# A change to a kernel

A Trainium2 kernel in Tile for eight cores. Each change is traced through the code before it is run; then its result is given, and at the end why.

## The inputs

From the reference program:

~~~python
kernel_name = 'mk_decoder_postln_d1_seqx_r4_54f300'
~~~

The reference program's inputs, by name, type and shape, before any split over the cores:

~~~text
x: bfloat16 [1, 2048, 256]
ctx_1024: bfloat16 [1, 1601, 256]
L0_attn_wq: bfloat16 [256, 256]
L0_attn_bq: bfloat16 [256]
L0_attn_wk: bfloat16 [256, 256]
L0_attn_bk: bfloat16 [256]
L0_attn_wv: bfloat16 [256, 256]
L0_attn_bv: bfloat16 [256]
L0_attn_wo: bfloat16 [256, 256]
L0_attn_bo: bfloat16 [256]
L0_xattn_learnable_matrix: bfloat16 [256, 256]
L0_ffn_shared_w1: bfloat16 [1024, 256]
L0_ffn_shared_w2: bfloat16 [256, 1024]
L0_ffn_experts_w1: bfloat16 [8, 1024, 256]
L0_ffn_experts_w2: bfloat16 [8, 256, 1024]
L0_ffn_gate_w: bfloat16 [8, 256]
~~~

## The kernel

This version passes the check below.

~~~python
from contextlib import ExitStack
import numpy as np
from concourse import mybir, bass
import ml_dtypes
BF = mybir.dt.bfloat16
F32 = mybir.dt.float32
AF = mybir.ActivationFunctionType
OP = mybir.AluOpType
PSUM = bass.MemoryType.PSUM
NKB = 16
LATE = 4
LO, HI = 1e-30, 1e34
UNITS = [[k] for k in range(8)] + [[8, 9], [10, 11, 12], [13, 14, 15]]
def input_shard_spec():
    return {}
def _mask_table():
    k = np.arange(128)[None, :, None]
    i = np.arange(16)[None, None, :]
    r = np.arange(8)[:, None, None]
    m = (k <= 8 * i + r).astype(np.float32)
    m = np.tile(m[:, :, None, :], (1, 1, 4, 1)).reshape(8, 128, 64)
    return m.astype(ml_dtypes.bfloat16)
def _limit_table():
    p = np.arange(128)[None, :, None]
    t = np.arange(2)[None, None, :]
    r = np.arange(8)[:, None, None]
    return (8 * (128 * t + p) + r).astype(np.float32)
def _const_table():
    par = (np.arange(128) % 32) // 16
    pm = np.stack([(par == 0) * 0.25, (par == 1) * 0.25], 1)
    cb = np.eye(256) - 1.0 / 256.0
    cb = cb.reshape(2, 128, 256).transpose(1, 0, 2).reshape(128, 512)
    rsc = np.where(np.arange(128) < 72, 1.0, 0.125)[:, None]
    m = np.concatenate([np.eye(128), cb, pm, rsc], 1)
    return m.astype(ml_dtypes.bfloat16)
def kernel(tc, ins, outs):
    nc = tc.nc
    V, A, PE, G, SP = nc.vector, nc.scalar, nc.tensor, nc.gpsimd, nc.sync
    ET = mybir.EngineType
    x = ins["x"]
    ctx = ins["ctx_1024"]
    masks_d = nc.inline_tensor(_mask_table(), name="masks_d")
    limit_d = nc.inline_tensor(_limit_table(), name="limit_d")
    const_d = nc.inline_tensor(_const_table(), name="const_d")
    def softmax_true_max(tc, sbt, KT, Qp, Vg, oT, ident, lim, kidx, every):
        with tc.tile_pool(name="fb", bufs=1) as fb, tc.tile_pool(name="fbs", bufs=1) as fs, \
                tc.tile_pool(name="psF", bufs=1, space=PSUM) as psF:
            on = fb.tile([128, 4, 2, 2, 2, 32], BF, name="on")
            oc = fb.tile([128, 4, 32], BF, name="oc")
            of = on[:].rearrange("p s h e t d -> p (s h e t d)")
            Qf = Qp[:].rearrange("p h e q -> p (h e q)")
            Kf = KT[:].rearrange("p h r k -> p (h r k)")
            Vf = Vg[:].rearrange("p r j (n h) -> p (r j) n h", h=16)
            G.iota(kidx[:], [[1, 2048]], base=0, channel_multiplier=0, allow_small_or_imprecise_dtypes=True)
            sm = every[:].rearrange("p t r d -> p (t r d)").bitcast(F32)
            V.memset(on[:], 0.0)
            q4, pq, ps = [hq.tile([128, 8, 256], BF, name="hT")[:].rearrange("p a b -> p (a b)") for _ in range(3)]
            q4 = q4[0:32, :].rearrange("p (s k) -> p s k", s=4)
            ps = ps[:, 0:1024].rearrange("p (k q) -> p k q", k=8)
            with tc.For_i(0, 2, head_align_engines=[]) as h:
                k4 = fs.tile([32, 4, 2048], BF, name="ks")
                for s in range(4):
                    A.dma_start(out=k4[:, s, :], in_=Kf[32 * s:32 * s + 32, bass.ds(h * 2048, 2048)])
                    A.dma_start(out=q4[:, s, :], in_=Qf[32 * s:32 * s + 32, bass.ds(h * 512, 512)])
                ks = k4[:].rearrange("p s k -> p (s k)")
                qs = q4.rearrange("p s k -> p (s k)")
                with tc.For_i(0, 4, head_align_engines=[]) as s, tc.For_i(0, 2, head_align_engines=[]) as e,                         tc.For_i(0, 2, head_align_engines=[]) as t:
                    sc = psF.tile([128, 2048], F32, name="sc")
                    for ch in range(4):
                        PE.matmul(sc[:, ch * 512:(ch + 1) * 512], qs[:, bass.ds(s * 512 + e * 256 + t * 128, 128)],
                                  ks[:, bass.ds(s * 2048 + ch * 512, 512)], start=True, stop=True)
                    V.tensor_scalar(sm, kidx[:], lim[:, bass.ds(t, 1)], -1e30, OP.is_gt, OP.mult)
                    V.tensor_tensor(sm, sm, sc[:], OP.add)
                    nm = fs.tile([128, 1], F32, name="nm")
                    V.reduce_max(nm[:], sm, axis=mybir.AxisListType.X)
                    V.tensor_scalar(nm[:], nm[:], -1.0, None, OP.mult)
                    A.activation(pq, sm, AF.Exp, bias=nm[:])
                    pa = fs.tile([128, 32], F32, name="pa")
                    V.memset(pa[:], 0.0)
                    with tc.For_i(0, 2, head_align_engines=[]) as g:
                        tq = psF.tile([128, 8, 128], BF, name="tq")
                        for kb in range(8):
                            PE.transpose(tq[:, kb, :], pq[:, bass.ds(g * 1024 + kb * 128, 128)], ident)
                        V.tensor_copy(ps[:], tq[:])
                        pv = psF.tile([128, 32], F32, name="pv")
                        for kb in range(8):
                            PE.matmul(pv[:].unsqueeze(2), ps[:, kb, :], Vf[:, bass.ds(g * 8 + kb, 1), :, bass.ds(h * 8 + s * 2 + e, 1)].rearrange("p k n h -> p (k n) h"), start=(kb == 0), stop=(kb == 7))
                        V.tensor_tensor(pa[:], pa[:], pv[:], OP.add)
                    rc = fs.tile([128, 1], F32, name="rc")
                    V.reciprocal(rc[:], pa[:, 16:17])
                    V.tensor_scalar(of[:, bass.ds(s * 256 + h * 128 + e * 64 + t * 32, 16)], pa[:, 0:16], rc[:], None, OP.mult)
            for t in range(2):
                to = psF.tile([128, 8, 128], BF, name="tq")
                for h in range(2):
                    for b in range(2):
                        for c in range(4):
                            V.tensor_copy(oc[:, c, :], on[:, 2 * b + c // 2, h, c % 2, t, :])
                        PE.transpose(to[:, 2 * h + b, :], oc[:].rearrange("p c d -> p (c d)"), ident)
                V.tensor_copy(oT[:, :, t * 128:(t + 1) * 128], to[:, 0:4, :])
    with ExitStack() as es:
        cp = es.enter_context(tc.tile_pool(name="const", bufs=1))
        wp = es.enter_context(tc.tile_pool(name="wts", bufs=1))
        sb = es.enter_context(tc.tile_pool(name="sb", bufs=1))
        xk = sb.tile([128, 2, 256], BF, name="xk")
        xl = sb.tile([128, 2, 256], BF, name="xl")
        xkT = sb.tile([128, 2, 256], BF, name="xkT")
        xlT = sb.tile([128, 2, 256], BF, name="xlT")
        Tn = sb.tile([128, 2, 256], BF, name="Tn")
        TT = sb.tile([128, 2, 2, 128], BF, name="TT")
        W1T = wp.tile([128, 2, 9, 1024], BF, name="W1T")
        W2T = wp.tile([128, 8, 9, 256], BF, name="W2T")
        mask = cp.tile([128, 64], BF, name="mask")
        cst = cp.tile([128, 643], BF, name="cst")
        ident = cst[:, 0:128]
        Cb = cst[:, 128:640].rearrange("p (c d) -> p c d", c=2)
        pm = cst[:, 640:642]
        rsc = cst[:, 642:643]
        wq = cp.tile([128, 2, 256], BF, name="wq")
        wk = cp.tile([128, 2, 256], BF, name="wk")
        wv = cp.tile([128, 2, 256], BF, name="wv")
        Lm = cp.tile([128, 2, 256], BF, name="Lm")
        bq = cp.tile([128, 2], BF, name="bq")
        bk = cp.tile([128, 2], BF, name="bk")
        bvb = cp.tile([128, 256], BF, name="bvb")
        bo = cp.tile([1, 256], BF, name="bo")
        gwT = cp.tile([128, 2, 8], BF, name="gwT")
        WoP = cp.tile([128, 4, 256], BF, name="WoP")
        avg = cp.tile([128, 128], BF, name="avg")
        WoPc = cp.tile([128, 4, 256], BF, name="WoPc")
        boc = cp.tile([1, 256], BF, name="boc")
        cs = cp.tile([128, 8], F32, name="cs")
        ones1 = cp.tile([1, 256], BF, name="ones1")
        nhalf = cp.tile([128, 2], F32, name="nhalf")
        Kl = sb.tile([128, 2, 256], BF, name="Kl")
        Vl = sb.tile([128, 2, 256], BF, name="Vl")
        Mp = sb.tile([128, 2, 256], BF, name="Mp")
        KT = sb.tile([128, 2, 8, 256], BF, name="KT")
        Vg = sb.tile([128, 8, 2, 512], BF, name="Vg")
        Mg = sb.tile([128, 8, 2, 256], BF, name="Mg")
        onr = sb.tile([128, 2, 16, 32], BF, name="onr")
        A.preload_act_table_set("gelu_and_others")
        pid = SP.partition_id()
        SP.dma_start(out=xk[:], in_=x[0, bass.ds(pid * 256, 256), :].rearrange("(t p) d -> p t d", p=128))
        xv = x[0].rearrange("(t p e) d -> e p t d", t=2, e=8)
        SP.dma_start(out=xl[:], in_=xv[bass.ds(pid, 1)].rearrange("e p t d -> (e p) t d"))
        SP.dma_start(out=Tn[:, 0, :], in_=ctx[0, bass.ds(pid * 200, 128), :])
        SP.dma_start(out=Tn[0:72, 1, :], in_=ctx[0, bass.ds(pid * 200 + 128, 72), :])
        SP.dma_start(out=Tn[72:73, 1, :], in_=ctx[0, 1600:1601, :])
        def wload(t, n):
            A.dma_start(out=t[:], in_=ins[n].rearrange("(c p) d -> p c d", p=128))
        def bload(t, n):
            G.dma_start(out=t[:], in_=ins[n].rearrange("(c p) -> p c", p=128))
        A.dma_start(out=cst[:], in_=const_d[:, :])
        wload(wk, "L0_attn_wk")
        bload(bk, "L0_attn_bk")
        wload(Lm, "L0_xattn_learnable_matrix")
        wload(wv, "L0_attn_wv")
        wload(wq, "L0_attn_wq")
        bload(bq, "L0_attn_bq")
        G.dma_start(out=bvb[:], in_=ins["L0_attn_bv"][:].partition_broadcast(128))
        wrm = cp.tile([128, 128], BF, name="wrm")
        V.memset(wrm[:], 0.5)
        onebits = float(np.array([0x3F803F80], np.uint32).view(np.float32)[0])
        Vo = Vg[:].rearrange("p r j d -> p (r j) d").bitcast(F32)
        V.memset(Vo[:, 0:8, 128:256], onebits)
        G.memset(Vo[:, 8:16, 128:256], onebits)
        lim = cp.tile([128, 2], F32, name="lim")
        kidx = cp.tile([128, 2048], F32, name="kidx")
        dum = cp.tile([128, 1], BF, name="dum")
        okm = cp.tile([128, 2, 16], BF, name="okm")
        ones_c = cp.tile([128, 1], BF, name="ones_c")
        flag = cp.tile([1, 1], mybir.dt.int32, name="flag")
        SP.dma_start(out=mask[:], in_=masks_d[bass.ds(pid, 1)].rearrange("e p f -> p (e f)"))
        V.memset(WoP[:], 0.0)
        V.memset(onr[:], 0.0)
        wo_v = ins["L0_attn_wo"].rearrange("(t c d) n -> c d t n", c=4, d=16)
        for c in range(4):
            SP.dma_start(out=WoP[32 * c:32 * c + 16, :, :], in_=wo_v[c])
        SP.dma_start(out=lim[:], in_=limit_d[bass.ds(pid, 1)].rearrange("e p f -> p (e f)"))
        SP.dma_start(out=bo[:], in_=ins["L0_attn_bo"].rearrange("(a d) -> a d", a=1))
        for c in range(2):
            SP.dma_start(out=gwT[:, c, :], in_=ins["L0_ffn_gate_w"][:, c * 128:(c + 1) * 128].rearrange("e p -> p e"))
        V.memset(ones1[:], 1.0)
        V.memset(nhalf[:], -0.5)
        V.memset(avg[:], 1.0 / 256.0)
        V.memset(ones_c[:], 1.0)
        g32 = sb.tile([128, 2, 256], F32, name="g32")
        gs = sb.tile([128, 2], F32, name="gs")
        rscf = sb.tile([128, 1], F32, name="rscf")
        V.tensor_copy(rscf[:], rsc)
        tact = sb.tile([128, 2, 256], BF, name="tact")
        Mb = cp.tile([128, 2, 256], BF, name="Mb")
        every = sb.tile([128, 2, 8, 256], BF, name="every")
        Qp = sb.tile([128, 2, 2, 256], BF, name="Qp")
        oT = sb.tile([128, 4, 256], BF, name="oT")
        hq = es.enter_context(tc.tile_pool(name="hq", bufs=6))
        sp = es.enter_context(tc.tile_pool(name="st2", bufs=2))
        psM = es.enter_context(tc.tile_pool(name="psM", bufs=1, space=PSUM))
        def pr_pre(pr, c):
            cc = slice(c * 128, (c + 1) * 128)
            o = pr[c][:, 0:256]
            for k in range(2):
                PE.matmul(o, Cb[:, k, cc], xlT[:, k, :], start=(k == 0), stop=False, skip_group_check=True)
            PE.matmul(o, boc[:, cc], ones1[:], start=False, stop=False, skip_group_check=True)
            for j in range(2):
                PE.matmul(o, WoPc[:, j, cc], oT[:, j, :], start=False, stop=False, skip_group_check=True)
        with tc.tile_pool(name="pts", bufs=6) as pts, \
                tc.tile_pool(name="psS", bufs=3, space=PSUM) as psS, \
                tc.tile_pool(name="psO", bufs=1, space=PSUM) as psO, \
                tc.manual_schedule(engines={ET.PE, ET.Activation, ET.DVE}):
            def qproj(h):
                q = psS.tile([128, 2, 512], F32, name="st")
                for c in range(2):
                    PE.matmul(q[:, 0, 0:256], wq[:, c, h * 128:(h + 1) * 128], xlT[:, c, :], start=(c == 0), stop=(c == 1))
                for e in range(2):
                    V.tensor_scalar(Qp[:, h, e, :], q[:, 0, 0:256], bq[:, h:h + 1], pm[:, e:e + 1], OP.add, OP.mult)
            def kproj(h):
                t = psS.tile([128, 2, 512], F32, name="st")
                for c in range(2):
                    PE.matmul(t[:, 0, 0:256], wk[:, c, h * 128:(h + 1) * 128], xkT[:, c, :], start=(c == 0), stop=(c == 1))
                V.tensor_scalar(Kl[:, h, :], t[:, 0, 0:256], bk[:, h:h + 1], None, OP.add)
            def vproj():
                t = psM.tile([128, 512], F32, name="pm")
                for j in range(2):
                    for c in range(2):
                        PE.matmul(t[:, j * 256:(j + 1) * 256], xkT[:, c, j * 128:(j + 1) * 128], wv[:, c, :], start=(c == 0), stop=(c == 1))
                for j in range(2):
                    V.tensor_tensor(Vl[:, j, :].rearrange("p (d h) -> p h d", h=16), t[:, j * 256:(j + 1) * 256].rearrange("p (h d) -> p h d", h=16),
                                    bvb[:].rearrange("p (h d) -> p h d", h=16), OP.add)
            n = (128, 73)
            def ttr():
                t = psS.tile([128, 2, 512], F32, name="st")
                t = t[:].bitcast(BF)
                for j in range(2):
                    for c in range(2):
                        PE.transpose(t[:, j, c * 128:c * 128 + n[j]], Tn[0:n[j], j, c * 128:(c + 1) * 128], ident[0:n[j], 0:n[j]])
                for j in range(2):
                    A.copy(TT[:, :, j, 0:n[j]], t[:, j, 0:256].rearrange("p (c k) -> p c k", c=2)[:, :, 0:n[j]])
            def tgelu():
                t = psS.tile([128, 2, 512], F32, name="st")
                for j in range(2):
                    for c in range(2):
                        PE.matmul(t[0:n[j], j, 0:256], TT[:, c, j, 0:n[j]], Lm[:, c, :], start=(c == 0), stop=(c == 1))
                for j in range(2):
                    A.activation(g32[0:n[j], j, :], t[0:n[j], j, 0:256], AF.Gelu, accum_out=gs[0:n[j], j:j + 1])
                A.preload_act_table_set("exp_and_others")
            def mpre():
                V.tensor_scalar(gs[:, 0:1], gs[:, 0:1], -1.0 / 256.0, None, OP.mult)
                V.tensor_scalar(gs[0:73, 1:2], gs[0:73, 1:2], -1.0 / 256.0, None, OP.mult)
                V.tensor_scalar(tact[:, 0, :], g32[:, 0, :], gs[:, 0:1], None, OP.add)
                V.tensor_scalar(tact[0:73, 1, :], g32[0:73, 1, :], gs[0:73, 1:2], rscf[0:73, :], OP.add, OP.mult)
            def mpart():
                t = psM.tile([128, 512], F32, name="pm")
                for c in range(2):
                    PE.matmul(t[:, c * 256:(c + 1) * 256], tact[:, 0, c * 128:(c + 1) * 128], Tn[:, 0, :], start=True, stop=False)
                    PE.matmul(t[:, c * 256:(c + 1) * 256], tact[0:73, 1, c * 128:(c + 1) * 128], Tn[0:73, 1, :], start=False, stop=True)
                V.tensor_copy(Mp[:], t[:].rearrange("p (c d) -> p c d", c=2))
            def msum(g):
                if g == 0:
                    mt.append(psM.tile([128, 512], F32, name="pm"))
                t = mt[0]
                PE.matmul(t[:], ident, Mg[:, g, :, :], start=(g == 0), stop=(g == 7))
                if g < 7:
                    return
                for c in range(2):
                    V.reduce_sum(cs[:, c:c + 1], t[:, c * 256:(c + 1) * 256], axis=mybir.AxisListType.X)
                V.tensor_scalar(cs[:, 0:2], cs[:, 0:2], -1.0 / 256.0, None, OP.mult)
                for c in range(2):
                    V.tensor_scalar(Mb[:, c, :], t[:, c * 256:(c + 1) * 256], cs[:, c:c + 1], None, OP.add)
            def center(j):
                w, o, nr = (WoP[:, j, :], WoPc[:, j, :], 128) if j < 4 else (bo[:], boc[:], 1)
                k = cs[0:nr, 2 + j:3 + j]
                V.reduce_sum(k, w, axis=mybir.AxisListType.X)
                V.tensor_scalar(k, k, -1.0 / 256.0, None, OP.mult)
                V.tensor_scalar(o, w, k, None, OP.add)
            steps = [(h, kbs) for h in range(2) for kbs in UNITS]
            NS = len(steps)
            fill = {i: [] for i in range(NS + 2)}
            def add(i, f, *a):
                fill[i].append((f, a))
            mt, prs = [], []
            for g, i in enumerate((8, 9, 11, 12, 13, 14, 15, 16)):
                add(i, msum, g)
            for j in range(5):
                add(2 + j, center, j)
            sts, pend, po = {}, {}, {}
            def S(i):
                h, kbs = steps[i]
                sts[i] = [psS.tile([128, 2, 512], F32, name="st") for _ in range(2)]
                off = 0
                for kb in kbs:
                    nq = 256 - 16 * kb
                    for s in range(4):
                        PE.matmul(sts[i][s // 2][:, s % 2, off:off + 2 * nq], KT[32 * s:32 * s + 32, h, kb // 2, (kb % 2) * 128:(kb % 2 + 1) * 128],
                                  Qp[32 * s:32 * s + 32, h, :, 16 * kb:256], start=True, stop=True, tile_position=(32 * s, 0))
                    off += 2 * nq
            def EX(i):
                h, kbs = steps[i]
                w = sum(2 * (256 - 16 * kb) for kb in kbs)
                pend[i] = []
                for p in range(2):
                    pt = pts.tile([128, 2, 512], BF, name="pt")
                    A.activation(pt[:, :, 0:w], sts[i][p][:, :, 0:w], AF.Exp)
                    o2 = 0
                    for kb in kbs:
                        nq = 256 - 16 * kb
                        v = pt[:, :, o2:o2 + 2 * nq].rearrange("p b (e q) -> p b e q", e=2)[:, :, :, 0:16]
                        V.tensor_tensor(v, v, mask[:].rearrange("p (b e q) -> p b e q", b=2, e=2), OP.mult)
                        o2 += 2 * nq
                    pend[i].append(pt)
            def PV(i):
                h, kbs = steps[i]
                if h not in po:
                    po[h] = psO.tile([128, 512], F32, name="po")
                for p in range(2):
                    pt = pend[i][p]
                    off = 0
                    for kb in kbs:
                        nq = 256 - 16 * kb
                        for c in range(4):
                            b, e = c // 2, c % 2
                            PE.matmul(po[h][32 * c:32 * c + 32, p * 256 + 16 * kb:(p + 1) * 256], Vh[:, kb, 8 * h + 4 * p + c::16],
                                      pt[:, b, off + e * nq:off + (e + 1) * nq], start=(kb == 0 and p == 0), stop=(kb == 15 and p == 1),
                                      tile_position=(0, 32 * c), skip_group_check=True)
                        off += 2 * nq
            def norm(h):
                tr = sb.tile([128, 16, 32], F32, name="tr")
                rl = sb.tile([128, 16], F32, name="rl")
                lc = sb.tile([128, 16], F32, name="lc")
                V.transpose(tr[:], po[h][:])
                V.tensor_scalar(lc[:], tr[:, :, 16], LO, HI, OP.max, OP.min)
                V.tensor_tensor(okm[:, h, :], lc[:], tr[:, :, 16], OP.is_equal)
                V.reciprocal(rl[:], tr[:, :, 16])
                V.tensor_tensor(onr[:, h, :, 0:16], tr[:, :, 0:16], rl[:].unsqueeze(2).to_broadcast([128, 16, 16]), OP.mult)
                if h == 0:
                    V.transpose(oT[:, 0:2, :], onr[:, 0, :, :])
            Vh = Vg[:].rearrange("p r j d -> p (r j) d")
            def xpose(dst, src, ev):
                t = psS.tile([128, 2, 512], F32, name="st")
                tb = t[:].bitcast(BF)[:, 0, 0:512].rearrange("p (c k) -> p c k", c=2)
                for k in range(2):
                    for c in range(2):
                        PE.transpose(tb[:, c, k * 128:(k + 1) * 128], src[:, k, c * 128:(c + 1) * 128], ident)
                ev(dst[:], tb)
            warm = psS.tile([128, 2, 512], F32, name="st")
            for _ in range(44):
                PE.matmul(warm[:, 0, 0:96], wrm[:], wrm[:, 0:96], start=True, stop=True)
            xpose(xkT, xk, V.tensor_copy)
            ttr()
            kproj(0)
            xpose(xlT, xl, A.copy)
            tgelu()
            qproj(0)
            vproj()
            kproj(1)
            qproj(1)
            with tc.collective(replica_groups=[list(range(8))], shared_outs=[KT[:], Vg[:], Mg[:]], sems=4) as cc:
                def send(i, dst, src, pat):
                    return cc.remote_dma_broadcast_einops(dst, src, remote_sem=cc.sems[i], repeat=pat)
                i0 = send(0, KT[:, 0], Kl[:, 0], "R p d -> S p R d")
                i1 = send(1, Vg[:, :, :, 0:256], Vl[:], "R p j d -> S p R j d")
                i2 = send(2, KT[:, 1], Kl[:, 1], "R p d -> S p R d")
                cc.wait_inc(cc.sems[0], i0, acquire=[KT[:, 0]])
                cc.wait_inc(cc.sems[1], i1, acquire=[Vg[:]])
                cc.wait_inc(cc.sems[2], i2, acquire=[KT[:, 1]])
                S(0)
                mpre()
                EX(0)
                S(1)
                mpart()
                i3 = send(3, Mg[:].rearrange("p r c d -> p r (c d)"), Mp[:].rearrange("p c d -> p (c d)"), "R p d -> S p R d")
                cc.wait_inc(cc.sems[3], i3, acquire=[Mg[:]])
            for e in range(9):
                s1 = ins["L0_ffn_shared_w1"][:, :] if e == 0 else ins["L0_ffn_experts_w1"][e - 1]
                s2 = ins["L0_ffn_shared_w2"][:, :] if e == 0 else ins["L0_ffn_experts_w2"][e - 1]
                SP.dma_start_transpose(out=W1T[:, :, e, :], in_=s1)
                SP.dma_start_transpose(out=W2T[:, :, e, :], in_=s2)
            for i in range(NS):
                if i > 0:
                    EX(i)
                    if i + 1 < NS:
                        S(i + 1)
                if i >= 1:
                    PV(i - 1)
                if i - 1 == 10:
                    norm(0)
                if i == NS - 1:
                    A.preload_act_table_set("silu_and_others")
                for f, a in fill[i]:
                    f(*a)
            PV(NS - 1)
            norm(1)
            pr = [psM.tile([128, 512], F32, name="pm")]
            pr_pre(pr, 0)
            fl = psS.tile([128, 2, 512], F32, name="st")[:, 0, :]
            PE.matmul(fl[0:1, 0:32], ones_c[:], okm[:].rearrange("p h j -> p (h j)"), start=True, stop=True)
            with nc.allow_low_precision(reason="counts up to 4096 are exact"):
                V.reduce_sum(flag[:], fl[0:1, 0:32], axis=mybir.AxisListType.X)
            V.transpose(oT[:, 2:4, :], onr[:, 1, :, :])
        psN = es.enter_context(tc.tile_pool(name="psN", bufs=1, space=PSUM, reuse_waits="tile"))
        pr.append(psN.tile([128, 512], F32, name="pn"))
        pr_pre(pr, 1)
        r1T = sb.tile([128, 2, 256], BF, name="r1T")
        x2 = sb.tile([128, 2, 256], BF, name="x2")
        x2T = sb.tile([128, 2, 256], BF, name="x2T")
        sq1 = sb.tile([128, 2, 256], BF, name="sq1")
        gts = sb.tile([128, 2, 8], F32, name="gts")
        acc = sb.tile([128, 2, 256], F32, name="acc")
        mine = sb.tile([128, 2, 256], BF, name="mine")
        def busy(psP, n):
            d = psP.tile([128, 512], F32, name="pd")
            for _ in range(4 * n):
                PE.matmul(d[:, 0:128], ident, W1T[:, 0, 0, 0:128], start=True, stop=True)
        def post(psP, warm):
            for c in range(2):
                for j in range(2, 4):
                    PE.matmul(pr[c][:, 0:256], WoPc[:, j, c * 128:(c + 1) * 128], oT[:, j, :], start=False,
                              stop=(j == 3), skip_group_check=True)
            V.tensor_copy(r1T[:, 0, :], pr[0][:, 0:256])
            A.copy(r1T[:, 1, :], pr[1][:, 0:256])
            warm and busy(psP, 1)
            A.activation(sq1[:], r1T[:], AF.Square, scale=float(np.sqrt(1e-5)))
            r2 = [psP.tile([128, 256], F32, name=f"pp{t}") for t in range(2)]
            v1 = pr[0][:, 256:258]
            mv = sp.tile([128, 2, 2], F32, name="mv")
            e1 = sp.tile([128, 2], F32, name="e1")
            rs = sp.tile([128, 2], F32, name="rs")
            for t in range(2):
                sl = slice(t * 128, (t + 1) * 128)
                for c in range(2):
                    PE.matmul(r2[t][:], r1T[:, c, sl], Mb[:, c, :], start=(c == 0), stop=False, skip_group_check=True)
                for c in range(2):
                    PE.matmul(r2[t][:, c * 128:(c + 1) * 128], r1T[:, c, sl], ident, start=False, stop=(c == 1), skip_group_check=True)
            for t in range(2):
                for c in range(2):
                    PE.matmul(v1[:, t:t + 1], sq1[:, c, t * 128:(t + 1) * 128], avg[:, 0:1], start=(c == 0), stop=(c == 1))
            for t in range(2):
                s6 = sp.tile([128, 6], F32, name="s6")
                V.bn_stats(s6[:], r2[t][:])
                V.bn_aggr(mv[:, t, :], s6[:])
                if t == 0:
                    V.tensor_scalar(e1[:], v1[:, 0:2], 1e-10, None, OP.add)
            V.tensor_tensor(rs[:], mv[:, :, 1], e1[:], OP.add)
            G.tensor_tensor(rs[:], rs[:], nhalf[:, 0:2], OP.pow)
            good = None
            if warm:
                good = nc.values_load(flag[:], min_val=0, max_val=4096)
                busy(psP, 4)
            V.tensor_scalar(x2[:, 0, :], r2[0][:], rs[:, 0:1], None, OP.mult)
            A.activation(x2[:, 1, :], r2[1][:], AF.Copy, scale=rs[:, 1:2])
            for t in range(2):
                pb = pr[t][:].bitcast(BF)[:, 0:256].rearrange("p (c d) -> p c d", c=2)
                for c in range(2):
                    PE.transpose(pb[:, c, :], x2[:, t, c * 128:(c + 1) * 128], ident)
                (V.tensor_copy if t == 0 else A.copy)(x2T[:, :, t * 128:(t + 1) * 128], pb)
            return good
        with tc.tile_pool(name="psP", bufs=1, space=PSUM) as psP, \
                tc.manual_schedule(engines={ET.PE, ET.Activation, ET.Pool, ET.DVE}):
            good = post(psP, True)
        with tc.If(good < 4096):
            softmax_true_max(tc, sb, KT, Qp, Vg, oT, ident, lim, kidx, every)
            pr_pre(pr, 0)
            pr_pre(pr, 1)
            with tc.tile_pool(name="psQ", bufs=1, space=PSUM) as psP:
                post(psP, False)
            for t in range(2):
                A.activation(dum[:], oT[:, 0, t * 128:t * 128 + 1], AF.Silu)
        with tc.tile_pool(name="psH", bufs=2, space=PSUM) as psH, \
                tc.tile_pool(name="psY", bufs=2, space=PSUM) as psY:
            hts = {}
            def gates():
                pg = pr[0]
                for t in range(2):
                    for c in range(2):
                        PE.matmul(pg[:, 8 * t:8 * t + 8], x2T[:, c, t * 128:(t + 1) * 128], gwT[:, c, :], start=(c == 0), stop=(c == 1))
                lg = sp.tile([128, 2, 8], F32, name="lg")
                m8 = sp.tile([128, 2, 8], F32, name="m8")
                nm = sp.tile([128, 2], F32, name="nm")
                th = sp.tile([128, 2, 8], F32, name="th")
                V.tensor_copy(lg[:], pg[:, 0:16].rearrange("p (t e) -> p t e", t=2))
                for t in range(2):
                    V.max(m8[:, t, :], lg[:, t, :])
                V.tensor_tensor(nm[:], m8[:, :, 0], m8[:, :, 1], OP.add)
                V.tensor_scalar(nm[:], nm[:], -0.5, None, OP.mult)
                return lg, m8, nm, th
            def gates2(lg, m8, nm, th):
                for t in range(2):
                    A.activation(th[:, t, :], lg[:, t, :], AF.Tanh, bias=nm[:, t:t + 1])
                    V.tensor_scalar(th[:, t, :], th[:, t, :], 1.0, 0.5, OP.add, OP.mult)
                    V.scalar_tensor_tensor(gts[:, t, :], lg[:, t, :], m8[:, t, 1:2], th[:, t, :], OP.is_ge, OP.mult)
            def g1(e):
                hT = hq.tile([128, 8, 256], BF, name="hT")
                hts[e] = hT
                for g in range(2):
                    ph = psH.tile([128, 4, 256], F32, name="ph")
                    for i in range(4):
                        hc = 4 * g + i
                        for c in range(2):
                            PE.matmul(ph[:, i, :], W1T[:, c, e, hc * 128:(hc + 1) * 128], x2T[:, c, :], start=(c == 0), stop=(c == 1))
                    A.activation(hT[:, 4 * g:4 * g + 4, :], ph[:], AF.Silu)
            def g2(e, ts=(0, 1)):
                for t in ts:
                    py = psY.tile([128, 256], F32, name="py")
                    for hc in range(8):
                        PE.matmul(py[:], hts[e][:, hc, t * 128:(t + 1) * 128], W2T[:, hc, e, :], start=(hc == 0), stop=(hc == 7))
                    if e == 0:
                        V.tensor_tensor(acc[:, t, :], py[:], x2[:, t, :], OP.add)
                    else:
                        V.scalar_tensor_tensor(acc[:, t, :], py[:], gts[:, t, e - 1:e], acc[:, t, :], OP.mult, OP.add)
            def ln3(t):
                s6 = sp.tile([128, 6], F32, name="s6")
                mv = sp.tile([128, 2], F32, name="mv")
                rs = sp.tile([128, 1], F32, name="rs")
                V.bn_stats(s6[:], acc[:, t, :])
                V.bn_aggr(mv[:], s6[:])
                V.tensor_scalar(rs[:], mv[:, 1:2], 1e-5, None, OP.add)
                G.tensor_tensor(rs[:], rs[:], nhalf[:, 0:1], OP.pow)
                return lambda: V.tensor_scalar(mine[:, t, :], acc[:, t, :], mv[:, 0:1], rs[:], OP.subtract, OP.mult)
            with tc.manual_schedule(engines={ET.PE, ET.Activation, ET.Pool, ET.DVE}):
                with tc.collective(replica_groups=[list(range(8))], shared_outs=[every[:]], sems=3) as cc:
                    g1(0)
                    gt = gates()
                    g1(1)
                    gates2(*gt)
                    g2(0)
                    for e in range(2, 9):
                        g1(e)
                        g2(e - 1, (0, 1) if e - 1 < LATE else (0,))
                    parts = ((0, 0, 128), (1, 0, 64), (1, 64, 128))
                    incs = []
                    def fin(k):
                        t, lo, hi = parts[k]
                        incs.append(cc.remote_dma_broadcast_einops(every[lo:hi, t], mine[lo:hi, t], remote_sem=cc.sems[k], repeat="R p d -> S p R d"))
                    g2(8, (0,))
                    sc = ln3(0)
                    g2(LATE, (1,))
                    sc()
                    fin(0)
                    for e in range(LATE + 1, 9):
                        g2(e, (1,))
                    ln3(1)()
                    fin(1)
                    fin(2)
                    for k, (t, lo, hi) in enumerate(parts):
                        cc.wait_inc(cc.sems[k], incs[k], acquire=[every[lo:hi, t]])
                ov = outs[0][0].rearrange("(t p r) d -> t p r d", t=2, p=128)
                for q, (t, lo, hi) in zip((SP, A, SP), parts):
                    q.dma_start(out=ov[t, lo:hi], in_=every[lo:hi, t])
~~~

## The check

Each version is built for the chip and then run in the instruction-level simulator with its race detector on. The run must end, and the outputs must be finite and agree with the reference within bounds. A version can fail by a data race, a semaphore race, a deadlock, NaN or inf, wrong values, a read of memory that it has not written, or a refusal by the build. The simulator fills memory that was never written with NaN and refuses most reads of bytes that still belong to an earlier tile. Tile gives a tile its slot at its first write; tiles of one tag take their slots in the order in which the code first writes them, while other ready work may be reordered; a deadlock over slots is found when the kernel is built. The race detector takes semaphore waits and drains, with what follows from them, as order. Queue order serves between TensorE's matmuls and transposes, except in the row-tile case below; on another engine it does not order a compute instruction's write after an earlier compute instruction's read, whatever the distance. It also counts as data races, when nothing orders them, two engines on one PSUM bank and 32-partition quadrant, reads included; two matmuls from different row tiles of one tiling mode into one bank and quadrant; and two Pool instructions in which different Q7 cores both read or both write the same 16 partitions, the cores being counted from each operand's start partition. A wait on an engine's compute instruction covers its earlier compute instructions. Most reads of SBUF or PSUM bytes last written under another tensor's name are refused, padding included.

## Change 1, to the kernel above

~~~diff
--- before.py
+++ after.py
@@ -25,13 +25,17 @@
     t = np.arange(2)[None, None, :]
     r = np.arange(8)[:, None, None]
     return (8 * (128 * t + p) + r).astype(np.float32)
+def _shift_matrix():
+    r = np.arange(128)
+    return (r[:, None] == (r[None, :] // 32) * 32 + 16 + r[None, :] % 16).astype(np.float32)
 def _const_table():
     par = (np.arange(128) % 32) // 16
     pm = np.stack([(par == 0) * 0.25, (par == 1) * 0.25], 1)
     cb = np.eye(256) - 1.0 / 256.0
     cb = cb.reshape(2, 128, 256).transpose(1, 0, 2).reshape(128, 512)
     rsc = np.where(np.arange(128) < 72, 1.0, 0.125)[:, None]
-    m = np.concatenate([np.eye(128), cb, pm, rsc], 1)
+    sel = (par == 1)[:, None] / 16.0
+    m = np.concatenate([np.eye(128), cb, pm, rsc, sel, _shift_matrix()], 1)
     return m.astype(ml_dtypes.bfloat16)
 def kernel(tc, ins, outs):
     nc = tc.nc
@@ -110,11 +114,12 @@
         W1T = wp.tile([128, 2, 9, 1024], BF, name="W1T")
         W2T = wp.tile([128, 8, 9, 256], BF, name="W2T")
         mask = cp.tile([128, 64], BF, name="mask")
-        cst = cp.tile([128, 643], BF, name="cst")
+        cst = cp.tile([128, 772], BF, name="cst")
         ident = cst[:, 0:128]
         Cb = cst[:, 128:640].rearrange("p (c d) -> p c d", c=2)
         pm = cst[:, 640:642]
         rsc = cst[:, 642:643]
+        shift = cst[:, 644:772]
         wq = cp.tile([128, 2, 256], BF, name="wq")
         wk = cp.tile([128, 2, 256], BF, name="wk")
         wv = cp.tile([128, 2, 256], BF, name="wv")
@@ -137,7 +142,7 @@
         KT = sb.tile([128, 2, 8, 256], BF, name="KT")
         Vg = sb.tile([128, 8, 2, 512], BF, name="Vg")
         Mg = sb.tile([128, 8, 2, 256], BF, name="Mg")
-        onr = sb.tile([128, 2, 16, 32], BF, name="onr")
+        onr = sb.tile([128, 16, 32], BF, name="onr")
         A.preload_act_table_set("gelu_and_others")
         pid = SP.partition_id()
         SP.dma_start(out=xk[:], in_=x[0, bass.ds(pid * 256, 256), :].rearrange("(t p) d -> p t d", p=128))
@@ -167,7 +172,7 @@
         lim = cp.tile([128, 2], F32, name="lim")
         kidx = cp.tile([128, 2048], F32, name="kidx")
         dum = cp.tile([128, 1], BF, name="dum")
-        okm = cp.tile([128, 2, 16], BF, name="okm")
+        okm = cp.tile([128, 16], BF, name="okm")
         ones_c = cp.tile([128, 1], BF, name="ones_c")
         flag = cp.tile([1, 1], mybir.dt.int32, name="flag")
         SP.dma_start(out=mask[:], in_=masks_d[bass.ds(pid, 1)].rearrange("e p f -> p (e f)"))
@@ -188,6 +193,13 @@
         gs = sb.tile([128, 2], F32, name="gs")
         rscf = sb.tile([128, 1], F32, name="rscf")
         V.tensor_copy(rscf[:], rsc)
+        sel = sb.tile([128, 1], F32, name="sel")
+        V.tensor_copy(sel[:], cst[:, 643:644])
+        cnt = sb.tile([128, 1], F32, name="cnt")
+        rl1 = sb.tile([128, 2, 256], BF, name="rl1")
+        ok1 = sb.tile([128, 2, 256], BF, name="ok1")
+        rls = sb.tile([128, 2, 256], BF, name="rls")
+        okc = sb.tile([128, 2, 256], BF, name="okc")
         tact = sb.tile([128, 2, 256], BF, name="tact")
         Mb = cp.tile([128, 2, 256], BF, name="Mb")
         every = sb.tile([128, 2, 8, 256], BF, name="every")
@@ -196,6 +208,13 @@
         hq = es.enter_context(tc.tile_pool(name="hq", bufs=6))
         sp = es.enter_context(tc.tile_pool(name="st2", bufs=2))
         psM = es.enter_context(tc.tile_pool(name="psM", bufs=1, space=PSUM))
+        r1T = sb.tile([128, 2, 256], BF, name="r1T")
+        x2 = sb.tile([128, 2, 256], BF, name="x2")
+        x2T = sb.tile([128, 2, 256], BF, name="x2T")
+        sq1 = sb.tile([128, 2, 256], BF, name="sq1")
+        gts = sb.tile([128, 2, 8], F32, name="gts")
+        acc = sb.tile([128, 2, 256], F32, name="acc")
+        mine = sb.tile([128, 2, 256], BF, name="mine")
         def pr_pre(pr, c):
             cc = slice(c * 128, (c + 1) * 128)
             o = pr[c][:, 0:256]
@@ -204,10 +223,66 @@
             PE.matmul(o, boc[:, cc], ones1[:], start=False, stop=False, skip_group_check=True)
             for j in range(2):
                 PE.matmul(o, WoPc[:, j, cc], oT[:, j, :], start=False, stop=False, skip_group_check=True)
+        def busy(d, n):
+            for _ in range(4 * n):
+                PE.matmul(d[:, 0:128], ident, W1T[:, 0, 0, 0:128], start=True, stop=True)
+        def post(pr, mk, warm):
+            d = mk() if warm else None
+            rt = mk()
+            for c in range(2):
+                for j in range(2, 4):
+                    PE.matmul(pr[c][:, 0:256], WoPc[:, j, c * 128:(c + 1) * 128], oT[:, j, :], start=False,
+                              stop=(j == 3), skip_group_check=True)
+            V.tensor_copy(r1T[:, 0, :], pr[0][:, 0:256])
+            A.copy(r1T[:, 1, :], pr[1][:, 0:256])
+            warm and busy(d[:, 0, :], 1)
+            A.activation(sq1[:], r1T[:], AF.Square, scale=float(np.sqrt(1e-5)))
+            r2 = [rt[:, t, 0:256] for t in range(2)]
+            if warm:
+                V.scalar_tensor_tensor(ok1[:], okc[:], 1.0, rl1[:], OP.mult, OP.is_equal, accum_out=cnt[:])
+            v1 = pr[0][:, 256:258]
+            mv = sp.tile([128, 2, 2], F32, name="mv")
+            e1 = sp.tile([128, 2], F32, name="e1")
+            rs = sp.tile([128, 2], F32, name="rs")
+            for t in range(2):
+                sl = slice(t * 128, (t + 1) * 128)
+                for c in range(2):
+                    PE.matmul(r2[t], r1T[:, c, sl], Mb[:, c, :], start=(c == 0), stop=False, skip_group_check=True)
+                for c in range(2):
+                    PE.matmul(r2[t][:, c * 128:(c + 1) * 128], r1T[:, c, sl], ident, start=False, stop=(c == 1), skip_group_check=True)
+            for t in range(2):
+                for c in range(2):
+                    PE.matmul(v1[:, t:t + 1], sq1[:, c, t * 128:(t + 1) * 128], avg[:, 0:1], start=(c == 0), stop=(c == 1))
+            for t in range(2):
+                s6 = sp.tile([128, 6], F32, name="s6")
+                V.bn_stats(s6[:], r2[t])
+                V.bn_aggr(mv[:, t, :], s6[:])
+                if t == 0:
+                    V.tensor_scalar(e1[:], v1[:, 0:2], 1e-10, None, OP.add)
+            V.tensor_tensor(rs[:], mv[:, :, 1], e1[:], OP.add)
+            G.tensor_tensor(rs[:], rs[:], nhalf[:, 0:2], OP.pow)
+            good = None
+            if warm:
+                fl = pr[0][0:1, 260:277]
+                PE.matmul(fl[:, 0:16], ones_c[:], okm[:], start=True, stop=True)
+                PE.matmul(fl[:, 16:17], sel[:], cnt[:], start=True, stop=True)
+                with nc.allow_low_precision(reason="counts up to 4096 are exact"):
+                    V.reduce_sum(flag[:], fl, axis=mybir.AxisListType.X)
+                busy(d[:, 0, :], 4)
+                good = nc.values_load(flag[:], min_val=0, max_val=4096)
+            V.tensor_scalar(x2[:, 0, :], r2[0], rs[:, 0:1], None, OP.mult)
+            A.activation(x2[:, 1, :], r2[1], AF.Copy, scale=rs[:, 1:2])
+            for t in range(2):
+                pb = pr[t].bitcast(BF)[:, 0:256].rearrange("p (c d) -> p c d", c=2)
+                for c in range(2):
+                    PE.transpose(pb[:, c, :], x2[:, t, c * 128:(c + 1) * 128], ident)
+                (V.tensor_copy if t == 0 else A.copy)(x2T[:, :, t * 128:(t + 1) * 128], pb)
+            return good
         with tc.tile_pool(name="pts", bufs=6) as pts, \
                 tc.tile_pool(name="psS", bufs=3, space=PSUM) as psS, \
                 tc.tile_pool(name="psO", bufs=1, space=PSUM) as psO, \
-                tc.manual_schedule(engines={ET.PE, ET.Activation, ET.DVE}):
+                ExitStack() as ms:
+            ms.enter_context(tc.manual_schedule(engines={ET.PE, ET.Activation, ET.DVE}))
             def qproj(h):
                 q = psS.tile([128, 2, 512], F32, name="st")
                 for c in range(2):
@@ -283,6 +358,12 @@
                 add(i, msum, g)
             for j in range(5):
                 add(2 + j, center, j)
+            def prefill(c):
+                pr.append(psM.tile([128, 512], F32, name="pm")[:] if c == 0 else psS.tile([128, 2, 512], F32, name="st")[:, 0, :])
+                pr_pre(pr, c)
+            pr = []
+            add(18, prefill, 0)
+            add(21, prefill, 1)
             sts, pend, po = {}, {}, {}
             def S(i):
                 h, kbs = steps[i]
@@ -329,11 +410,11 @@
                 lc = sb.tile([128, 16], F32, name="lc")
                 V.transpose(tr[:], po[h][:])
                 V.tensor_scalar(lc[:], tr[:, :, 16], LO, HI, OP.max, OP.min)
-                V.tensor_tensor(okm[:, h, :], lc[:], tr[:, :, 16], OP.is_equal)
+                V.tensor_tensor(okm[:], lc[:], tr[:, :, 16], OP.is_equal)
                 V.reciprocal(rl[:], tr[:, :, 16])
-                V.tensor_tensor(onr[:, h, :, 0:16], tr[:, :, 0:16], rl[:].unsqueeze(2).to_broadcast([128, 16, 16]), OP.mult)
+                V.tensor_tensor(onr[:, :, 0:16], tr[:, :, 0:16], rl[:].unsqueeze(2).to_broadcast([128, 16, 16]), OP.mult)
                 if h == 0:
-                    V.transpose(oT[:, 0:2, :], onr[:, 0, :, :])
+                    V.transpose(oT[:, 0:2, :], onr[:])
             Vh = Vg[:].rearrange("p r j d -> p (r j) d")
             def xpose(dst, src, ev):
                 t = psS.tile([128, 2, 512], F32, name="st")
@@ -389,87 +470,32 @@
                 for f, a in fill[i]:
                     f(*a)
             PV(NS - 1)
-            norm(1)
-            pr = [psM.tile([128, 512], F32, name="pm")]
-            pr_pre(pr, 0)
-            fl = psS.tile([128, 2, 512], F32, name="st")[:, 0, :]
-            PE.matmul(fl[0:1, 0:32], ones_c[:], okm[:].rearrange("p h j -> p (h j)"), start=True, stop=True)
-            with nc.allow_low_precision(reason="counts up to 4096 are exact"):
-                V.reduce_sum(flag[:], fl[0:1, 0:32], axis=mybir.AxisListType.X)
-            V.transpose(oT[:, 2:4, :], onr[:, 1, :, :])
-        psN = es.enter_context(tc.tile_pool(name="psN", bufs=1, space=PSUM, reuse_waits="tile"))
-        pr.append(psN.tile([128, 512], F32, name="pn"))
-        pr_pre(pr, 1)
-        r1T = sb.tile([128, 2, 256], BF, name="r1T")
-        x2 = sb.tile([128, 2, 256], BF, name="x2")
-        x2T = sb.tile([128, 2, 256], BF, name="x2T")
-        sq1 = sb.tile([128, 2, 256], BF, name="sq1")
-        gts = sb.tile([128, 2, 8], F32, name="gts")
-        acc = sb.tile([128, 2, 256], F32, name="acc")
-        mine = sb.tile([128, 2, 256], BF, name="mine")
-        def busy(psP, n):
-            d = psP.tile([128, 512], F32, name="pd")
-            for _ in range(4 * n):
-                PE.matmul(d[:, 0:128], ident, W1T[:, 0, 0, 0:128], start=True, stop=True)
-        def post(psP, warm):
-            for c in range(2):
-                for j in range(2, 4):
-                    PE.matmul(pr[c][:, 0:256], WoPc[:, j, c * 128:(c + 1) * 128], oT[:, j, :], start=False,
-                              stop=(j == 3), skip_group_check=True)
-            V.tensor_copy(r1T[:, 0, :], pr[0][:, 0:256])
-            A.copy(r1T[:, 1, :], pr[1][:, 0:256])
-            warm and busy(psP, 1)
-            A.activation(sq1[:], r1T[:], AF.Square, scale=float(np.sqrt(1e-5)))
-            r2 = [psP.tile([128, 256], F32, name=f"pp{t}") for t in range(2)]
-            v1 = pr[0][:, 256:258]
-            mv = sp.tile([128, 2, 2], F32, name="mv")
-            e1 = sp.tile([128, 2], F32, name="e1")
-            rs = sp.tile([128, 2], F32, name="rs")
-            for t in range(2):
-                sl = slice(t * 128, (t + 1) * 128)
-                for c in range(2):
-                    PE.matmul(r2[t][:], r1T[:, c, sl], Mb[:, c, :], start=(c == 0), stop=False, skip_group_check=True)
-                for c in range(2):
-                    PE.matmul(r2[t][:, c * 128:(c + 1) * 128], r1T[:, c, sl], ident, start=False, stop=(c == 1), skip_group_check=True)
-            for t in range(2):
-                for c in range(2):
-                    PE.matmul(v1[:, t:t + 1], sq1[:, c, t * 128:(t + 1) * 128], avg[:, 0:1], start=(c == 0), stop=(c == 1))
-            for t in range(2):
-                s6 = sp.tile([128, 6], F32, name="s6")
-                V.bn_stats(s6[:], r2[t][:])
-                V.bn_aggr(mv[:, t, :], s6[:])
-                if t == 0:
-                    V.tensor_scalar(e1[:], v1[:, 0:2], 1e-10, None, OP.add)
-            V.tensor_tensor(rs[:], mv[:, :, 1], e1[:], OP.add)
-            G.tensor_tensor(rs[:], rs[:], nhalf[:, 0:2], OP.pow)
-            good = None
-            if warm:
-                good = nc.values_load(flag[:], min_val=0, max_val=4096)
-                busy(psP, 4)
-            V.tensor_scalar(x2[:, 0, :], r2[0][:], rs[:, 0:1], None, OP.mult)
-            A.activation(x2[:, 1, :], r2[1][:], AF.Copy, scale=rs[:, 1:2])
-            for t in range(2):
-                pb = pr[t][:].bitcast(BF)[:, 0:256].rearrange("p (c d) -> p c d", c=2)
-                for c in range(2):
-                    PE.transpose(pb[:, c, :], x2[:, t, c * 128:(c + 1) * 128], ident)
-                (V.tensor_copy if t == 0 else A.copy)(x2T[:, :, t * 128:(t + 1) * 128], pb)
-            return good
-        with tc.tile_pool(name="psP", bufs=1, space=PSUM) as psP, \
-                tc.manual_schedule(engines={ET.PE, ET.Activation, ET.Pool, ET.DVE}):
-            good = post(psP, True)
+            ms.close()
+            ms.enter_context(tc.manual_schedule(engines={ET.PE, ET.Activation, ET.Pool, ET.DVE}))
+            pl = psS.tile([128, 2, 512], F32, name="st")
+            for p in range(2):
+                with nc.allow_low_precision(reason="softmax weights are rounded to bf16 as well"):
+                    V.reciprocal(rl1[:, p, :], po[1][:, p * 256:(p + 1) * 256])
+                PE.matmul(pl[:, p, 0:256], shift, rl1[:, p, :], start=True, stop=True)
+            G.tensor_scalar(okc[:], rl1[:], 1.0 / HI, 1.0 / LO, OP.max, OP.min)
+            for p in range(2):
+                A.copy(rls[:, p, :], pl[:, p, 0:256])
+                V.tensor_tensor(oT[:, 2 + p, :], po[1][:, p * 256:(p + 1) * 256], rls[:, p, :], OP.mult)
+            good = post(pr, lambda: psS.tile([128, 2, 512], F32, name="st"), True)
         with tc.If(good < 4096):
             softmax_true_max(tc, sb, KT, Qp, Vg, oT, ident, lim, kidx, every)
-            pr_pre(pr, 0)
-            pr_pre(pr, 1)
-            with tc.tile_pool(name="psQ", bufs=1, space=PSUM) as psP:
-                post(psP, False)
+            with tc.tile_pool(name="psQ", bufs=1, space=PSUM) as psQ:
+                pr = [psQ.tile([128, 512], F32, name=f"pq{c}")[:] for c in range(2)]
+                pr_pre(pr, 0)
+                pr_pre(pr, 1)
+                post(pr, lambda: psQ.tile([128, 2, 512], F32, name="st"), False)
             for t in range(2):
                 A.activation(dum[:], oT[:, 0, t * 128:t * 128 + 1], AF.Silu)
         with tc.tile_pool(name="psH", bufs=2, space=PSUM) as psH, \
                 tc.tile_pool(name="psY", bufs=2, space=PSUM) as psY:
             hts = {}
             def gates():
-                pg = pr[0]
+                pg = psM.tile([128, 512], F32, name="pm")
                 for t in range(2):
                     for c in range(2):
                         PE.matmul(pg[:, 8 * t:8 * t + 8], x2T[:, c, t * 128:(t + 1) * 128], gwT[:, c, :], start=(c == 0), stop=(c == 1))
~~~

### Trace

1. Hunks in order.
 - `_shift_matrix` is new. `_const_table` gains `sel` (1 column) and the shift matrix (128 columns).
 - `cst` grows from 643 to 772 columns, with `shift = cst[:, 644:772]`.
 - `onr` and `okm` lose their head axis. New SBUF tiles are `sel`, `cnt`, `rl1`, `ok1`, `rls`, `okc`. `r1T` to `mine` move earlier within `sb`.
 - `busy` and `post` move up; `post` takes `pr` and `mk`, `busy` takes `d` and `n`. `r2` becomes two banks of an `st` tile. The flag is counted inside `post`, in `pr[0][0:1, 260:277]`.
 - `prefill` runs at fills 18 (tag `pm`) and 21 (tag `st`). `norm` now serves h=0 only.
 - The tail replaces `norm(1)` by reciprocal, shift matmul and multiply, under a second `manual_schedule` that includes Pool.
 - The `If` gets its own `psQ` tiles; `psN` and `psP` go. `gates` takes a new `pm` tile.

2. Constants. The columns are 128 + 512 + 2 + 1 + 1 + 128 = 772. `sel` sits at 643 and the shift at 644..771. A bf16 1/16 is exact. `sel` and `shift` are filled by the one DMA into `cst`, whose write Tile orders before the reads. Closed.

3. What does the shift matmul deliver? `PE.matmul(pl[:, p, 0:256], shift, rl1[:, p, :])` gives out[m] = sum over r of shift[r, m]·rl1[r]. The one nonzero r is (m//32)·32 + 16 + m%16: m=0 takes row 16, m=15 row 31, m=16 row 16, m=127 row 127. In `PV`, `Vh[:, kb, 8 * h + 4 * p + c::16]` takes 32 columns. Sixteen lie below 256 (values) and sixteen in 256..511 (the ones from the `onebits` memsets). So rows 16..31 of each group all hold the softmax sum, and each value row receives its own 1/sum.

4. Does the layout of `oT` hold? The old path transposed 32x32 blocks, scaled, and transposed back, so `oT[:, 2 + p, q]` equalled `po[1][:, p*256+q]` times 1/sum, with rows 16..31 of each group zero. Now those rows hold about 1. `WoP` is zero there by `V.memset(WoP[:], 0.0)`, and `center` adds minus the row mean, which is 0 for a zero row. The product vanishes.

5. Can the reciprocal of value rows poison the matmul, as 0·inf? `po[1]` is fully written: kb=0 covers all 256 columns for each p and all four groups. A value row would have to be exactly zero, or below about 1e-38, to give inf in bf16. It is a weighted sum of projected data plus bias, so this is not expected. Huge finite values times 0 give 0. The reciprocal's rounding to bf16 costs about 0.2 to 0.4 percent per query and head, comparable with the bf16 softmax weights.

6. Flag count. `okm` for h=0 gives 128·16 = 2048. `okc` is `rl1` clamped to [1e-34, 1e30]; both are bf16, so equality is exact inside the range. `cnt` on a sum row is 512, and 64 such rows times 512/16 give 2048. The total is 4096, so `good < 4096` is false. If `accum_out` combined differently, the count could send the run into the slow path, which recomputes `oT` and `x2T` anyway, or exceed `max_val`; the summed count fits the constant. `sel` and `cnt` are both F32, and fp32 operands are accepted by matmul.

7. PSUM in the tail. The pools use psM 1 bank, psS 3·2, psO 1, total 8. Tag `st` after `EX(21)`: `sts[21]` holds two slots and prefill(1) takes the third, freed since `EX(20)` read it. `pl` then takes a slot freed by `EX(21)`, and `d` the other. `rt` needs a fourth place while `pr[1]` lives until its transpose, which itself depends on `r2`. Is this a slot deadlock? `pl` ends with the two `A.copy(rls...)`, which need only the reciprocals and shift matmuls and come before the first `r2` matmul. Slots come from a free pool, not a strict ring, so `rt` takes the slot of `pl`. A strict ring would deadlock; the free pool closes it.

8. `pm` at fill 18: `msum(7)` ran at fill 16 and its last readers are the `Mb` writes, so the slot frees before prefill(0). `pr_pre` needs `oT[:, 0:2]`, written by `norm(0)` at i=11, and `WoPc`, `boc` from fills 2..6. Both are ready. `pr[0]` and `pr[1]` exist before `post`.

9. Shared banks. The Trainium skill's PSUM page says that two engines may not touch one bank and quadrant at once, and that `first_mm` clears bits for the whole bank. In `pr[0]` the group over 0:256 ends at j=3 before the `v1` matmuls. The `fl` matmuls start after those groups are finished and accumulate into nothing older. `fl` lies in the same tile as `v1` and `pb`, so Tile serializes PE against the DVE reads by bank. While `A.copy` reads `pl[:, 0]`, PE may write `pl[:, 1]`, which is another bank. `r2[0]` and `r2[1]` are separate banks too. Only DVE reads `po[1]` in the tail.

10. Engine legality. `G.tensor_scalar(okc[:], rl1[:], ...)` touches SBUF only. The `oT` multiply has one PSUM tensor input and one in SBUF, within the DVE limit of one PSUM input. The bf16 reciprocal stands under `allow_low_precision`; `reduce_sum` into int32 does too. All operands of Pool's compute instructions start at partition 0, so no core mapping differs.

11. Schedule contexts. `ms.close()` pops the only entry and the stack is reused; pools close after it. With `norm(1)` go the old `okm` and `onr` reads of head 1, and no reader of the head 1 part of either remains.

12. The slow path. psF takes 4+1+1 banks plus psM 1 = 7. psQ then takes 1+1+2 plus 1 = 5. `pr_pre` opens the new tiles with `start`. With `warm` false, `d` is None and never indexed. Later psH 4 + psY 2 + psM 1 = 7, and `gates` writes its own `pm` tile before reading it.

13. SBUF is tight, so bytes per partition, padded to 32:
 - wts 73,728; const 21,984; sb 72,000; hq 24,576; st2 704. Sum 192,992.
 - `fb` and `fbs` inside the `If`: 2,048 + 256 + 16,384 + 96 = 18,784. Total 211,776.
 - The skill's SBUF page gives about 208 KiB usable, which leaves about 1,100. Growth over the previous version is 3,360. `pts` (12,288) is closed by then. It fits, though any further reserve above about 1 KB would break it.

14. Weighing. No certain fault was found. The riskiest new access is the first write of `rt`, which lives beside `pr[1]` and `d` in three slots; it closes because `A.copy(rls[:, p, :], pl[:, p, 0:256])` ends `pl` first. Next comes the SBUF margin (H), then an exact zero in a value row (E). The forecast is that the version passes.

Verdict before the run: it passes the check (chance of passing: 77 in 100).

### Result

The version passed the check.

## Why change 1 passed

A near version produced NaN or inf:

~~~text
concourse.bass_interp.WorkerFailure: Worker process crashed during simulation: 1 (exit code 1), 2 (exit code 1), 3 (exit code 1), 4 (exit code 1), 5 (exit code 1), 6 (exit code 1), 7 (exit code 1), 8 (exit code 1)
Worker 1 raised bass_rust.NonfiniteError: dt.bfloat16@ok1_185_set:[[512, 128], [1, 512]]_scaled_and_biased has 7 nonfinite elements, 0.01068115234375%
(The other workers' errors are in this exception's `raised`, and on stderr.)
~~~

From that version to this one:

~~~diff
--- before.py
+++ after.py
@@ -35,5 +35,5 @@
     cb = cb.reshape(2, 128, 256).transpose(1, 0, 2).reshape(128, 512)
     rsc = np.where(np.arange(128) < 72, 1.0, 0.125)[:, None]
-    sel = (par == 1)[:, None] * 32.0
+    sel = (par == 1)[:, None] / 16.0
     m = np.concatenate([np.eye(128), cb, pm, rsc, sel, _shift_matrix()], 1)
     return m.astype(ml_dtypes.bfloat16)
@@ -240,5 +240,5 @@
             r2 = [rt[:, t, 0:256] for t in range(2)]
             if warm:
-                A.activation(okc[:], ok1[:], AF.Square, scale=1e34, accum_out=cnt[:])
+                V.scalar_tensor_tensor(ok1[:], okc[:], 1.0, rl1[:], OP.mult, OP.is_equal, accum_out=cnt[:])
             v1 = pr[0][:, 256:258]
             mv = sp.tile([128, 2, 2], F32, name="mv")
@@ -258,6 +258,4 @@
                 V.bn_stats(s6[:], r2[t])
                 V.bn_aggr(mv[:, t, :], s6[:])
-                if t == 0 and warm:
-                    V.tensor_scalar(cnt[:], cnt[:], 0.0, None, OP.is_equal)
                 if t == 0:
                     V.tensor_scalar(e1[:], v1[:, 0:2], 1e-10, None, OP.add)
@@ -481,5 +479,4 @@
                 PE.matmul(pl[:, p, 0:256], shift, rl1[:, p, :], start=True, stop=True)
             G.tensor_scalar(okc[:], rl1[:], 1.0 / HI, 1.0 / LO, OP.max, OP.min)
-            G.tensor_tensor(ok1[:], okc[:], rl1[:], OP.subtract)
             for p in range(2):
                 A.copy(rls[:, p, :], pl[:, p, 0:256])
~~~

The fragile place is the flag count, which runs over all 128 rows of `rl1`, although only the 64 sum rows matter. Value rows hold 1/x of signed sums. A negative one is clamped by `G.tensor_scalar(okc[:], rl1[:], 1.0 / HI, 1.0 / LO, OP.max, OP.min)` to 1e-34.

The near version then formed `ok1` as `okc` minus `rl1`, about |rl1| on such an element, and fed it to `AF.Square, scale=1e34`. The scaled value passes fp32's 3.4e38 once |rl1| exceeds about 3.4e4, which means a negative weighted sum smaller in size than about 2.9e-5. The message names `ok1`'s `scaled_and_biased` with 7 nonfinite elements of 128·512 = 65,536, which is the printed 0.0107 percent. That they are near-zero negative value rows is likely; the message names no rows.

In the passing version `OP.is_equal` turns each element into 0 or 1, so `cnt` lies between 0 and 512 per row and `sel[:]` multiplies the value rows by 0. If every softmax sum is inside the limits, sum rows give 64·512/16 = 2048, and with 2048 from `okm` the total is 4096. The deciding facts come from the message and the code. An exactly zero value row would still give inf; not run.

On a chip. No chip run of this version is shown, and a pass in the simulator leaves that open.

The trace in hindsight. The forecast was right. Step 6 checked the flag by recounting 2048 + 2048 = 4096, but it spoke only of sum rows and never followed a negative value row through the clamp, where the near version broke.

Step 13 is false: "2,048 + 256 + 16,384 + 96 = 18,784". `pa` is [128, 32] in F32, 128 bytes, so `nm`, `pa` and `rc` take 192; the sum is 18,880, the total 211,872, and about 1,000 bytes remain.

Step 5's "this is not expected" was a guess about data; the pass settles it for these inputs. The pass also settles the build doubts: the slot of `rt` and the SBUF margin. It does not exercise the slow path if the count reached 4096.

To carry over. When a validity test is moved from selected rows to a whole tile, follow the rows that are to be masked out, negative and near-zero values included, through every scaling before the mask, since masking by a later zero does not help an overflow that has already happened.
